# A change to a kernel

A Trainium2 kernel in raw Bass. Each change is traced through the code before it is run; then its result is given, and at the end why.

## The inputs

From the reference program:

~~~python
kernel_name = 'mk_macaron_d1_jaxref_r8_faab82'
_drawn_inputs = setup_inputs
def setup_inputs(seed: int=0):
    np.random.seed(seed)
    _w = jnp.asarray
    def _L0_attn_setup():
        import jax, jax.numpy as jnp
        import numpy as np
        B, S, D = (2, 256, 256)
        H, HD = (16, 128)
        NEG_INF = -1e+30
        def _rope_tables(seq_len, head_dim):
            freqs = 1.0 / 10000.0 ** (np.arange(0, head_dim, 2, dtype=np.float32) / head_dim)
            pos = np.arange(seq_len, dtype=np.float32)
            ang = np.outer(pos, freqs)
            return (jnp.asarray(np.cos(ang)), jnp.asarray(np.sin(ang)))
        def _apply_rope(x, cos, sin):
            x1 = x[..., 0::2]
            x2 = x[..., 1::2]
            rx1 = x1 * cos - x2 * sin
            rx2 = x1 * sin + x2 * cos
            return jnp.stack([rx1, rx2], axis=-1).reshape(x.shape)
        key = jax.random.key(seed)
        ks = jax.random.split(key, 5)
        scale = 1.0 / np.sqrt(D)
        return {'x': jax.random.normal(ks[0], (B, S, D), dtype=jnp.float32), 'Wq': jax.random.normal(ks[1], (D, H * HD), dtype=jnp.float32) * scale, 'Wk': jax.random.normal(ks[2], (D, H * HD), dtype=jnp.float32) * scale, 'Wv': jax.random.normal(ks[3], (D, H * HD), dtype=jnp.float32) * scale, 'Wo': jax.random.normal(ks[4], (H * HD, D), dtype=jnp.float32) * scale}
    _L0_attn_in = _L0_attn_setup()
    def _L0_ffn_setup():
        import jax, jax.numpy as jnp
        import numpy as np
        NUM_EXPERTS = 4
        key = jax.random.key(seed)
        k1, k2, k3 = jax.random.split(key, 3)
        B, N, H = (8, 256, 256)
        E = NUM_EXPERTS
        I = H * 4 // E
        x = jax.random.normal(k1, (B, N, H), dtype=jnp.float32)
        gate_up_proj = jax.random.normal(k2, (E, H, 2 * I), dtype=jnp.float32) * 0.02
        down_proj = jax.random.normal(k3, (E, I, H), dtype=jnp.float32) * 0.02
        return {'x': x, 'gate_up_proj': gate_up_proj, 'down_proj': down_proj}
    _L0_ffn_in = _L0_ffn_setup()
    _d = {'L0_attn_x': _L0_attn_in['x'], 'L0_attn_Wq': _L0_attn_in['Wq'], 'L0_attn_Wk': _L0_attn_in['Wk'], 'L0_attn_Wv': _L0_attn_in['Wv'], 'L0_attn_Wo': _L0_attn_in['Wo'], 'L0_ffn_gate_up_proj': _L0_ffn_in['gate_up_proj'], 'L0_ffn_down_proj': _L0_ffn_in['down_proj']}
    _x0 = _d['L0_attn_x']
    _d['L0_attn_x'] = jax.random.normal(jax.random.fold_in(jax.random.key(seed), 1), (4, 1024, 256), dtype=_x0.dtype)
    del _x0
    return _d
def setup_inputs(seed=0):
    import zlib
    import numpy as np
    out = dict(_drawn_inputs(seed))
    spreads = {}
    factors = {'L0_ffn_gate_up_proj': 3.498, 'L0_ffn_down_proj': 3.497}
    for name, (base, spread) in spreads.items():
        noise = np.random.default_rng([zlib.crc32(name.encode()), seed]).standard_normal(out[name].shape)
        drawn = base * np.exp(spread * noise) if base else spread * noise
        out[name] = jnp.asarray(drawn.astype(out[name].dtype))
    for name, factor in factors.items():
        out[name] = (out[name] * factor).astype(out[name].dtype)
    return out
~~~

## The kernel

This version passes the check below. Parts that the changes do not touch are left out, as marked.

~~~python
from contextlib import ExitStack
import concourse.bass as bass
import numpy as np
from concourse import mybir
ALU = mybir.AluOpType
ACT = mybir.ActivationFunctionType
AX = mybir.AxisListType
F32 = mybir.dt.float32
F32R = mybir.dt.float32r
P = 128
B, S, D = 4, 1024, 256
H, HD = 16, 128
E, I = 4, 256
EPS = 1e-5
NEG = -1e30
KT = D // P
CH = 512
NCH = S // CH
NT = S // P
PAIRS = H // 2
NPAIR = B * PAIRS
HALF = HD // 2
CTX_LO_DONE_CREDIT = 1
EXP_DONE_CREDIT = 3
INNER_DONE_CREDIT = 2
INNER_LO_CREDIT = 2
OUT_ADDED_CREDIT = 1
OUT_FILLED_CREDIT = 1
P_TURNED_CREDIT = 3
PT_LO_DONE_CREDIT = 2
STORED_CREDIT = 16
XNT_STORED_CREDIT = 32
Y_ADDED_CREDIT = 2
Y_DONE_CREDIT = 2
def passes(hi_a, lo_a, hi_b, lo_b):
    return (hi_a, hi_b), (hi_a, lo_b), (lo_a, hi_b)
def f(ap):
    return ap.bitcast(F32)
def ffn_stage(nc, tag, src, dst, gate_up, down, ident, xnt):
    post = xnt is not None
    with ExitStack() as ctx:
        def sb(name, shape, dt=F32):
            return ctx.enter_context(nc.sbuf_tensor(tag + name, shape, dt))
        def ps(name, shape):
            return ctx.enter_context(nc.psum_tensor(tag + name, shape, F32))
        def signal(name):
            return ctx.enter_context(nc.semaphore(tag + name))
# ... lines 48 to 59 left out
        xt_hi = sb("xt_hi", [P, KT, E, NCH, P], F32R)
        xt_lo = sb("xt_lo", [P, KT, E, NCH, P], F32R)
# ... lines 62 to 102 left out
        dve_own = signal("dve_own")
# ... lines 104 to 120 left out
            def batch(k, last):
                if not last:
                    sp.wait_ge(res_copied, k + 1)
                    sp.sem_inc(sp_own, 1)
                    sp.dma_start(x_in[:, :, :, :], src[k + 1].rearrange("(c p e) d -> p c e d", c=NCH, e=E)).then_inc(x_loaded, 16)
                sp.wait_ge(y_added, E * k + E + Y_ADDED_CREDIT)
                sp.sem_inc(sp_own, 1)
                sp.dma_start(dst[k].rearrange("(c p e) d -> p c e d", c=NCH, e=E), x_out[:, :, :, :]).then_inc(stored, 16)
                if post:
                    sp.wait_ge(turned_lo, groups * k + (8 if last else 12))
                    sp.sem_inc(sp_own, 1)
                    sp.dma_start(xnt[k, 0], f(xo_hi[:, :, :])).then_inc(xnt_stored, 16)
                    sp.dma_start(xnt[k, 1], f(xo_lo[:, :, :])).then_inc(xnt_stored, 16)
# ... lines 134 to 147 left out
            def batch(k, last):
                for e in range(E):
                    pool.wait_ge(inner_hi, E * k + e + 1)
                    pool.wait_ge(y_done, E * k + e - 1 + Y_DONE_CREDIT)
                    pool.tensor_tensor(in_lo[:, e % 2].rearrange("p a b -> p (a b)"), inner[:, e % 2],
                                       f(in_hi[:, e % 2].rearrange("p a b -> p (a b)")), ALU.subtract).then_inc(inner_lo, 1)
                    if e == 0 and not last:
                        root(norms * k + 1, 0)
                if post:
                    root(norms * k + (1 if last else 2), 1)
# ... lines 158 to 321 left out
            def batch(k, last):
                pe.wait_ge(turned_lo, groups * k + 4)
                gate_up_of(k, 0)
                gate_up_of(k, 1)
                down_of(k, 0)
                gate_up_of(k, 2)
                down_of(k, 1)
                gate_up_of(k, 3)
                down_of(k, 2)
                if not last:
                    turn_in(norms * k + 1, groups * k + 4)
                down_of(k, 3)
                if post:
                    turn_out(norms * k + (1 if last else 2), groups * k + (4 if last else 8))
# ... lines 336 to 341 left out
STEPS = 2 * NT
def chunks(s):
    h, i = divmod(s, NT)
    first = 12 * h + (i if i < 4 else 4 + 2 * (i - 4))
    return [(first + c, c, min(CH, P * (i + 1) - CH * c)) for c in range(i // 4 + 1)]
NCHUNK = sum(len(chunks(s)) for s in range(STEPS))
QKV_FILLS = {3 + n: f for n, f in enumerate([("q", 0), ("q", 1), ("q", 2), ("q", 3), ("k", 0), ("k", 1), ("k", 2),
                                             ("k", 3), ("v", 0), ("v", 1), ("v", 2), ("v", 3)])}
OUT_FILLS = {0: 0, 1: 1, 4: 2, 5: 3, 8: 4, 9: 5, 12: 6, 13: 7}
FILLS = []
for _s in range(STEPS):
    if _s in QKV_FILLS:
        FILLS.append(QKV_FILLS[_s])
    if _s in OUT_FILLS:
        FILLS.append(("o", OUT_FILLS[_s]))
WEIGHTS = [(0, "q"), (3, "k"), (6, "o"), (7, "v")]
W_INDEX = {w: n for n, (_, w) in enumerate(WEIGHTS)}
RDEN_BEFORE = 1
W_BEFORE = 3
def bank(kind, idx, m):
    if isinstance(m, int) and m == 0:
        return idx % 2
    return FILLS.index((kind, idx)) % 2
def attention_stage(nc, src, dst, xnt, wq, wk, wv, wo, rope, mask, ident):
    with ExitStack() as ctx:
        def sb(name, shape, dt=F32):
            return ctx.enter_context(nc.sbuf_tensor(name, shape, dt))
        def ps(name, shape):
            return ctx.enter_context(nc.psum_tensor(name, shape, F32))
        def signal(name):
            return ctx.enter_context(nc.semaphore(name))
# ... lines 373 to 375 left out
        xt_hi = sb("xt_hi", [P, KT, S], F32R)
        xt_lo = sb("xt_lo", [P, KT, S], F32R)
        x = sb("x", [P, NT, D])
        cs = sb("cs", [P, 4, 2, 256])
        msk = sb("msk", [P, P])
# ... lines 381 to 384 left out
        qk_raw = sb("qk_raw", [P, 2, 2, S])
        qk_hi = sb("qk_hi", [P, 2, 2, S], F32R)
        qk_lo = sb("qk_lo", [P, 2, 2, S], F32R)
# ... lines 388 to 395 left out
        part_max = sb("part_max", [P, 2, 4])
        neg_max = sb("neg_max", [P, 4])
# ... lines 398 to 400 left out
        ps_s = ps("ps_s", [P, 3, CH])
        ps_t = ps("ps_t", [P, 2, CH])
        ps_c = ps("ps_c", [P, CH])
        ps_f = ps("ps_f", [P, 2, CH])
        const_in = signal("const_in")
        raw_in = {w: signal(f"raw_in_{w}") for w in "qkvo"}
        q_scaled = signal("q_scaled")
        w_hi_done = signal("w_hi_done")
        w_lo_done = signal("w_lo_done")
        xt_in = signal("xt_in")
        x_in = [signal(f"x_in{c}") for c in range(2)]
        x_out = [signal(f"x_out{c}") for c in range(2)]
        zeroed = signal("zeroed")
        qk_filled = signal("qk_filled")
        v_filled = signal("v_filled")
        out_filled = signal("out_filled")
        prod_done = signal("prod_done")
        rot_done = signal("rot_done")
        parted = signal("parted")
        shifted = [signal(f"shifted{g}") for g in range(4)]
        qk_hi_done = signal("qk_hi_done")
        qk_lo_done = signal("qk_lo_done")
# ... lines 423 to 425 left out
        scored = signal("scored")
        part_done = signal("part_done")
        max_done = signal("max_done")
        exp_done = signal("exp_done")
        p_turned = signal("p_turned")
# ... lines 431 to 439 left out
        dve_own = signal("dve_own")
        def batches(eng, body):
            with eng.Fori(0, B) as b:
                body(b * PAIRS, b, "first")
                with eng.Fori(1, PAIRS - 1) as p:
                    body(b * PAIRS + p, b, "middle")
                body(b * PAIRS + PAIRS - 1, b, "last")
        def weight_view(t, w):
            return t[:, :, :].rearrange("p k (two f) -> p k two f", two=2) if w in "qk" else t[:, :, :]
        def raw_view(w):
            return raw[w][:, :, :].rearrange("p k (f two) -> p k two f", two=2) if w in "qk" else raw[w][:, :, :]
        block = ctx.enter_context(nc.Block())
        @block.sync
        def _(sp):
            w_dram = {"q": wq, "k": wk, "v": wv}
            def load_raw(w, pair):
                if w == "o":
                    view = wo[bass.ds(pair * 2 * HD, 2 * HD), :].rearrange("(h p) d -> p h d", p=P)
                else:
                    view = w_dram[w][:, bass.ds(pair * 2 * HD, 2 * HD)].rearrange("(k p) n -> p k n", p=P)
                sp.dma_start(raw[w][:, :, :], view).then_inc(raw_in[w], 16)
            def load_xt(batch):
                sp.dma_start(f(xt_hi[:, :, :]), xnt[batch, 0]).then_inc(xt_in, 16)
                sp.dma_start(f(xt_lo[:, :, :]), xnt[batch, 1]).then_inc(xt_in, 16)
            def shift(m, g):
                sp.wait_ge(rot_done, 8 * m + 2 * g + 2)
                sp.sem_inc(sp_own, 1)
                kind, cols = g // 2, slice(CH * (g % 2), CH * (g % 2) + CH)
                sp.dma_start(qk_raw[HALF:P, kind, 1, cols], qk_raw[HALF:P, kind, 0, cols]).then_inc(parted, 16)
                sp.dma_start(qk_raw[0:HALF, kind, 1, cols], rot2[HALF:P, g % 2]).then_inc(shifted[g], 16)
                sp.wait_ge(parted, 16 * (4 * m + g + 1))
                sp.sem_inc(sp_own, 1)
                sp.dma_start(qk_raw[HALF:P, kind, 0, cols], rot2[0:HALF, g % 2]).then_inc(shifted[g], 16)
            def rows(t, b, c):
                return t[b].rearrange("(t p) d -> p t d", p=P)[:, 4 * c:4 * c + 4]
            def turn_over_x(n, b, c, store):
                sp.wait_ge(out_added, 8 * n + 2 * c + 2 + OUT_ADDED_CREDIT)
                sp.sem_inc(sp_own, 1)
                if store:
                    sp.dma_start(rows(dst, b - 1, c), x[:, 4 * c:4 * c + 4]).then_inc(x_out[c], 16)
                    sp.wait_ge(x_out[c], 16 * b)
                    sp.sem_inc(sp_own, 1)
                sp.dma_start(x[:, 4 * c:4 * c + 4], rows(src, b, c)).then_inc(x_in[c], 16)
            def body(n, b, p, kind, store=True):
                def next_raw(w, at):
                    sp.wait_ge(w_lo_done, W_BEFORE + 4 * n + W_INDEX[w] + 1)
                    sp.sem_inc(sp_own, 1)
                    load_raw(w, (p + at) % PAIRS)
                if kind == "last":
                    sp.wait_ge(v_filled, 4 * n + 4)
                    sp.sem_inc(sp_own, 1)
                    load_xt((b + 1) % B)
                next_raw("q", 2)
                if kind == "first":
                    turn_over_x(n, b, 0, store)
                next_raw("k", 2)
                shift(n + 1, 0)
                if kind == "first":
                    turn_over_x(n, b, 1, store)
                shift(n + 1, 1)
                next_raw("o", 1)
                next_raw("v", 2)
                shift(n + 1, 2)
                shift(n + 1, 3)
            def batch(b, store):
                body(b * PAIRS, b, 0, "first", store)
                with sp.Fori(1, PAIRS - 1) as p:
                    body(b * PAIRS + p, b, p, "middle")
                body(b * PAIRS + PAIRS - 1, b, PAIRS - 1, "last")
# ... lines 509 to 511 left out
            sp.dma_start(cs[:, :, :, :], rope).then_inc(const_in, 16)
            sp.dma_start(msk[:, :], mask).then_inc(const_in, 16)
            sp.dma_start(idn[:, :], ident).then_inc(const_in, 16)
            load_raw("o", 0)
            for n, w in enumerate("qkv"):
                sp.wait_ge(w_lo_done, n + 1)
                load_raw(w, 1)
            for g in range(4):
                shift(0, g)
            batch(0, False)
            with sp.Fori(1, B) as b:
                batch(b, True)
            for c in range(2):
                sp.wait_ge(out_added, 8 * NPAIR + 2 * c + 2 + OUT_ADDED_CREDIT)
                sp.dma_start(rows(dst, B - 1, c), x[:, 4 * c:4 * c + 4]).then_inc(x_out[c], 16)
            for c in range(2):
                sp.wait_ge(x_out[c], 16 * B)
            for w in "qkvo":
                sp.wait_ge(raw_in[w], 16 * (NPAIR + (1 if w == "o" else 2)))
        @block.gpsimd
        def _(pool):
            def weight_lo(w, count, used, n_used):
                pool.wait_ge(w_hi_done, count)
                if used is not None:
                    pool.wait_ge(used, n_used)
                pool.tensor_tensor(weight_view(w_lo[w], w), raw_view(w), weight_view(f(w_hi[w][:, :, :]), w),
                                   ALU.subtract).then_inc(w_lo_done, 1)
            def rotate(m, idx):
                kind, t = divmod(idx, 4)
                g = idx // 2
                cols = slice(256 * t, 256 * t + 256)
                pool.wait_ge(prod_done, 8 * m + idx + 1)
                if idx % 2 == 0:
                    before = 32 * (m + 1) if g >= 2 else 32 * m
                    if not (isinstance(before, int) and before == 0):
                        pool.wait_ge(shifted[(g + 2) % 4], before)
                pool.tensor_tensor(qk_raw[:, kind, 0, cols], prod_a[:, idx % 2, 0], prod_a[:, idx % 2, 1], ALU.subtract)
                pool.tensor_tensor(rot2[:, g % 2, 256 * (t % 2):256 * (t % 2) + 256], prod_b[:, idx % 2, 0],
                                   prod_b[:, idx % 2, 1], ALU.add).then_inc(rot_done, 1)
            def qk_low(m, h, kind):
                pool.wait_ge(qk_hi_done, 4 * m + 2 * h + kind + 1)
                pool.tensor_tensor(qk_lo[:, kind, h], qk_raw[:, kind, h], f(qk_hi[:, kind, h]),
                                   ALU.subtract).then_inc(qk_lo_done, 1)
            def v_low(m, h):
                pool.wait_ge(v_hi_done, 2 * m + h + 1)
                cols = slice(HD * h, HD * h + HD)
                pool.tensor_tensor(v_lo[:, :, cols], v_raw[:, :, cols], f(v_hi[:, :, cols]),
                                   ALU.subtract).then_inc(v_lo_done, 1)
            def body(n, b, kind_of_body):
                for s in range(STEPS):
                    if s == 0:
                        qk_low(n, 1, 0)
                    if s == 1:
                        qk_low(n, 1, 1)
                    if s == 2:
                        v_low(n, 0)
                    if s == 3:
                        pool.wait_ge(qk_lo_done, 4 * n + 4)
                    if 3 <= s < 11:
                        rotate(n + 1, s - 3)
                    if s == 5:
                        v_low(n, 1)
                    if s in (12, 13):
                        qk_low(n + 1, 0, s - 12)
                    for idx, (step, w) in enumerate(WEIGHTS):
                        if step == s:
                            used, count = {"q": (qk_filled, 8 * n + 4), "k": (qk_filled, 8 * n + 8),
                                           "v": (v_filled, 4 * n + 4), "o": (out_filled, 8 * n + 4)}[w]
                            weight_lo(w, W_BEFORE + 4 * n + idx + 1, used, count)
            pool.memset(f(pt_hi[1][:, :, :]), 0.0).then_inc(zeroed, 1)
            pool.memset(f(v_lo[:, :, HD:]), 0.0).then_inc(zeroed, 1)
            for n, w in enumerate("qkv"):
                weight_lo(w, n + 1, None, 0)
            for idx in range(8):
                rotate(0, idx)
            for kind in range(2):
                qk_low(0, 0, kind)
            batches(pool, body)
        @block.scalar
        def _(act):
            def v_copy(m, idx):
                act.wait_ge(v_filled, 4 * m + idx + 1)
                act.activation(v_raw[:, 2 * idx:2 * idx + 2].rearrange("p t d -> p (t d)"), ps_f[:, bank("v", idx, m)],
                               ACT.Copy).then_inc(v_raw_done, 1)
            def qk_high(m, h, kind, n_scored):
                act.wait_ge(rot_done, 8 * m + 4 * kind + 4)
                for g in (2 * kind, 2 * kind + 1):
                    act.wait_ge(shifted[g], 32 * (m + 1))
                if n_scored is not None:
                    act.wait_ge(scored, n_scored)
                act.activation(qk_hi[:, kind, h], qk_raw[:, kind, h], ACT.Copy).then_inc(qk_hi_done, 1)
            def v_high(m, h, sig, n):
                act.wait_ge(v_raw_done, 4 * m + 4)
                act.wait_ge(sig, n)
                cols = slice(HD * h, HD * h + HD)
                act.activation(v_hi[:, :, cols], v_raw[:, :, cols], ACT.Copy).then_inc(v_hi_done, 1)
            def exps(n, s, slot_used=True):
                act.wait_ge(max_done, STEPS * n + s + 1)
                if slot_used:
                    before = chunks(s - 2)[-1][0] if s >= 2 else chunks(s - 2 + STEPS)[-1][0] - NCHUNK
                    act.wait_ge(p_turned, NCHUNK * n + before + 1 + P_TURNED_CREDIT)
                h, i = divmod(s, NT)
                for ci, c, k in chunks(s):
                    act.activation(probs[:, s % 2, CH * c:CH * c + k], ps_s[:, ci % 3, 0:k], ACT.Exp,
                                   bias=neg_max[:, s % 4:s % 4 + 1],
                                   accum_out=den[:, h, i, c:c + 1]).then_inc(exp_done, 1)
# ... lines 618 to 622 left out
            def ctx_high(n, k):
                act.wait_ge(pv_done, 4 * n + k + 1)
                act.wait_ge(out_filled, 8 * n + 2 * k + 2 + OUT_FILLED_CREDIT)
                act.activation(ctx_hi[:, :], ps_c[:, :], ACT.Copy).then_inc(ctx_hi_done, 1)
            def body(n, b, kind_of_body):
                for s in range(STEPS):
                    if s in QKV_FILLS and QKV_FILLS[s][0] == "v":
                        if QKV_FILLS[s][1] == 0:
                            act.wait_ge(v_lo_done, 2 * n + 2)
                        v_copy(n + 1, QKV_FILLS[s][1])
                    for ci, c, k in chunks(s):
                        pt_high(n, s, ci, c, k)
                    if s + 1 < STEPS:
                        exps(n, s + 1)
                    else:
                        exps(n + 1, 0)
                    if s % 4 == 3:
                        ctx_high(n, s // 4)
                    for step, w in WEIGHTS:
                        if step == s:
                            if w == "q":
                                act.wait_ge(q_scaled, n + 2)
                                act.wait_ge(qk_filled, 8 * n + 4)
                            else:
                                act.wait_ge(raw_in[w], 16 * n + (16 if w == "o" else 32))
                                used, count = {"k": (qk_filled, 8 * n + 8), "v": (v_filled, 4 * n + 4),
                                               "o": (out_filled, 8 * n + 4)}[w]
                                act.wait_ge(used, count)
                            act.activation(weight_view(w_hi[w], w), raw_view(w), ACT.Copy).then_inc(w_hi_done, 1)
                    if s in (0, 1):
                        qk_high(n, 1, s, NCHUNK * n + 1)
                    if s == 2:
                        v_high(n, 0, p_turned, NCHUNK * n + 1)
                    if s == 5:
                        v_high(n, 1, pv_done, 4 * n + 1)
                    if s in (12, 13):
                        qk_high(n + 1, 0, s - 12, NCHUNK * n + NCHUNK // 2)
            act.sem_inc(exp_done, EXP_DONE_CREDIT)
            for w in "qkv":
                if w == "q":
                    act.wait_ge(q_scaled, 1)
                else:
                    act.wait_ge(raw_in[w], 16)
                act.activation(weight_view(w_hi[w], w), raw_view(w), ACT.Copy).then_inc(w_hi_done, 1)
            for idx in range(4):
                v_copy(0, idx)
            for kind in range(2):
                qk_high(0, 0, kind, None)
            exps(0, 0, False)
            batches(act, body)
            for k in range(1):
                ctx_high(NPAIR, 0)
        @block.vector
        def _(dve):
            def scale_q(m):
                dve.wait_ge(raw_in["q"], 16 * (m + 1))
                dve.tensor_scalar(raw["q"][:, :, :], raw["q"][:, :, :], float(1.0 / np.sqrt(HD)), None,
                                  ALU.mult).then_inc(q_scaled, 1)
            def products(m, idx):
                kind, t = divmod(idx, 4)
                pair = ps_f[:, bank("qk"[kind], t, m)].rearrange("p (a n) -> p a n", a=2)
                dve.wait_ge(qk_filled, 8 * m + idx + 1)
                before = 8 * m + idx - 1
                if not (isinstance(before, int) and before <= 0):
                    dve.wait_ge(rot_done, before)
                dve.tensor_tensor(prod_a[:, idx % 2], pair, cs[:, t], ALU.mult)
                dve.tensor_tensor(prod_b[:, idx % 2], pair, cs[:, t, ::-1], ALU.mult).then_inc(prod_done, 1)
            parts = [0]
            for s in range(STEPS):
                i = s % NT
                parts.append(parts[-1] + (1 if i == 0 else 2 if i <= 4 else 3))
            def maxima(n, s):
                i = s % NT
                at = 0
                done = (0 if isinstance(n, int) and n == 0 else parts[STEPS] * n) + parts[s]
                for ci, c, k in chunks(s):
                    dve.wait_ge(scored, NCHUNK * n + ci + 1)
                    diagonal = c == i // 4
                    if diagonal:
                        dve.sem_inc(dve_own, 1)
                        own = ps_s[:, ci % 3, k - P:k]
                        dve.tensor_tensor_reduce(own, own, msk[:, :], 1.0, -3e38, ALU.add, ALU.max,
                                                 part_max[:, s % 2, at:at + 1]).then_inc(part_done, 1)
                        at += 1
                        k -= P
                    if k:
                        dve.tensor_reduce(part_max[:, s % 2, at:at + 1], ps_s[:, ci % 3, 0:k], AX.X, ALU.max)\
                           .then_inc(part_done, 1)
                        at += 1
                dve.wait_ge(part_done, done + at)
                dve.tensor_reduce(neg_max[:, s % 4:s % 4 + 1], part_max[:, s % 2, 0:at], AX.X, ALU.max,
                                  negate=True).then_inc(max_done, 1)
            def pt_low(n, s, ci, c, k):
                i = s % NT
                at = (slice(4 * c, 4 * c + k // P), slice(P * (i % 4), P * (i % 4) + P))
                dve.wait_ge(pt_hi_done, NCHUNK * n + ci + 1)
                dve.tensor_tensor(pt_lo[i // 4][:, at[0], at[1]], ps_t[:, ci % 2, 0:k].rearrange("p (j q) -> p j q", q=P),
                                  f(pt_hi[i // 4][:, at[0], at[1]]), ALU.subtract).then_inc(pt_lo_done, 1)
            def ctx_low(n, k):
                dve.wait_ge(ctx_hi_done, 4 * n + k + 1)
# ... lines 723 to 734 left out
            def add_out(n, w, kind):
                h = 1 if w < 4 else 0
                dve.wait_ge(out_filled, 8 * n + w + 1 + OUT_FILLED_CREDIT)
                for u in range(2):
                    t = 4 * (w // 2 % 2) + 2 * (w % 2) + u
                    last = dve.scalar_tensor_tensor(out=x[:, t], in0=ps_f[:, bank("o", w, n), D * u:D * u + D],
                                                    scalar=rden[:, h, t:t + 1], in1=x[:, t], op0=ALU.mult, op1=ALU.add)
                last.then_inc(out_added, 1)
            def body(n, b, kind_of_body):
                for s in range(STEPS):
                    if s == 0:
                        scale_q(n + 1)
                    if s in QKV_FILLS and QKV_FILLS[s][0] != "v":
                        kind, t = QKV_FILLS[s]
                        products(n + 1, 4 * "qk".index(kind) + t)
                    work = chunks(s)
                    pt_low(n, s, *work[0])
                    if s + 1 < STEPS:
                        maxima(n, s + 1)
                    else:
                        maxima(n + 1, 0)
                    if len(work) > 1:
                        pt_low(n, s, *work[1])
                    if s in OUT_FILLS:
# ... lines 759 to 776 left out
            dve.wait_ge(const_in, 48)
            for idx in range(8):
                products(0, idx)
            maxima(0, 0)
            batches(dve, body)
            add_out(NPAIR, 0, None)
            add_out(NPAIR, 1, None)
# ... lines 784 to 787 left out
        def _(pe):
            def bank_free(n, kind, idx):
                at = FILLS.index((kind, idx)) - 2
                before, j = FILLS[at]
                back = 1 if at < 0 else 0
                if before == "o":
                    pe.wait_ge(out_added, 8 * (n - back) + j + 1 + OUT_ADDED_CREDIT)
                elif before == "v":
                    pe.wait_ge(v_raw_done, 4 * (n + 1 - back) + j + 1)
                else:
                    pe.wait_ge(prod_done, 8 * (n + 1 - back) + 4 * "qk".index(before) + j + 1)
            def fill(m, kind, idx):
                out = ps_f[:, bank(kind, idx, m)]
                if kind == "v":
# ... lines 802 to 855 left out
            def body(n, b, kind_of_body):
                for s in range(STEPS):
                    h, i = divmod(s, NT)
                    m, nxt = (n, s + 1) if s + 1 < STEPS else (n + 1, 0)
                    if s == STEPS - 1:
                        pe.wait_ge(qk_lo_done, 4 * m + 2)
                    if s == NT - 1:
                        pe.wait_ge(qk_lo_done, 4 * n + 4)
                    scores(m, nxt, 0)
                    if s in QKV_FILLS:
                        kind, idx = QKV_FILLS[s]
                        if kind == "q" and idx == 0 and kind_of_body == "last":
                            pe.wait_ge(xt_in, 32 * b + 64)
                        if idx == 0:
                            pe.wait_ge(w_lo_done, W_BEFORE + 4 * n + W_INDEX[kind] + 1)
                        bank_free(n, kind, idx)
                        fill(n + 1, kind, idx)
                    if i == 0:
                        pe.wait_ge(ctx_lo_done, 4 * n + 2 * h + CTX_LO_DONE_CREDIT)
                        pe.wait_ge(pt_lo_done, NCHUNK * n + 12 * h + PT_LO_DONE_CREDIT)
                    if i == 4:
                        pe.wait_ge(ctx_lo_done, 4 * n + 2 * h + 1 + CTX_LO_DONE_CREDIT)
# ... lines 878 to 895 left out
                        turn(n, s, 1)
            pe.sem_inc(out_filled, OUT_FILLED_CREDIT)
            pe.sem_inc(p_turned, P_TURNED_CREDIT)
            pe.wait_ge(xt_in, 32)
            order = [(kind, idx) for kind in "qkv" for idx in range(4)]
            for at, (kind, idx) in enumerate(order):
                if idx == 0:
                    pe.wait_ge(w_lo_done, "qkv".index(kind) + 1)
                if at >= 2:
                    before, j = order[at - 2]
                    if before == "v":
                        pe.wait_ge(v_raw_done, j + 1)
                    else:
                        pe.wait_ge(prod_done, 4 * "qk".index(before) + j + 1)
                fill(0, kind, idx)
            pe.wait_ge(const_in, 48)
            pe.wait_ge(qk_lo_done, 2)
            scores(0, 0, 0)
            pe.wait_ge(v_raw_done, 4)
# ... lines 915 to 937 left out
_INS = ['L0_attn_x', 'L0_attn_Wq', 'L0_attn_Wk', 'L0_attn_Wv', 'L0_attn_Wo', 'L0_ffn_gate_up_proj', 'L0_ffn_down_proj']
def macaron(nc, x, wq, wk, wv, wo, gate_up, down, rope, mask, ident, out):
    x1 = nc.dram_tensor("x1", [B, S, D], F32).ap()
    x2 = nc.dram_tensor("x2", [B, S, D], F32).ap()
    xnt = nc.dram_tensor("xnt", [B, 2, P, KT * S], F32).ap().rearrange("b h p (k t) -> b h p k t", k=KT)
# ... lines 943 to 945 left out
def kernel(**inputs):
# ... lines 947 to 952 left out
    for name, value in [(name, inputs[name]) for name in _INS] + list(constants().items()):
        a = _np.ascontiguousarray(value)
        arrays[f"in_{name}_dram"] = a
        args.append(nc.dram_tensor(f"in_{name}_dram", a.shape, _mybir.dt.from_np(a.dtype), kind="ExternalInput").ap())
    args.append(nc.dram_tensor("out_0_dram", (B, S, D), F32, kind="ExternalOutput").ap())
# ... lines 958 to 961 left out
~~~

## The check

Each version is built for the chip and then run in the instruction-level simulator with its race detector on. The run must end, and the outputs must be finite and agree with the reference within bounds. A version can fail by a data race, a semaphore race, a deadlock, NaN or inf, wrong values, a read of memory that it has not written, or a refusal by the build. The simulator fills memory that was never written with NaN and refuses most reads of bytes that still belong to an earlier tile.

## Change 1, to the kernel above

~~~diff
--- before.py
+++ after.py
@@ -345,8 +345,9 @@
     first = 12 * h + (i if i < 4 else 4 + 2 * (i - 4))
     return [(first + c, c, min(CH, P * (i + 1) - CH * c)) for c in range(i // 4 + 1)]
 NCHUNK = sum(len(chunks(s)) for s in range(STEPS))
-QKV_FILLS = {3 + n: f for n, f in enumerate([("q", 0), ("q", 1), ("q", 2), ("q", 3), ("k", 0), ("k", 1), ("k", 2),
-                                             ("k", 3), ("v", 0), ("v", 1), ("v", 2), ("v", 3)])}
+QK_ORDER = [("q", 0), ("q", 1), ("k", 0), ("k", 1), ("q", 2), ("q", 3), ("k", 2), ("k", 3)]
+QKV_ORDER = QK_ORDER + [("v", 0), ("v", 1), ("v", 2), ("v", 3)]
+QKV_FILLS = dict(zip((2, 3, 4, 5, 6, 7, 10, 11, 12, 13, 14, 15), QKV_ORDER))
 OUT_FILLS = {0: 0, 1: 1, 4: 2, 5: 3, 8: 4, 9: 5, 12: 6, 13: 7}
 FILLS = []
 for _s in range(STEPS):
@@ -354,10 +355,14 @@
         FILLS.append(QKV_FILLS[_s])
     if _s in OUT_FILLS:
         FILLS.append(("o", OUT_FILLS[_s]))
-WEIGHTS = [(0, "q"), (3, "k"), (6, "o"), (7, "v")]
+WEIGHTS = [(1, "v"), (6, "o"), (8, "q"), (12, "k")]
 W_INDEX = {w: n for n, (_, w) in enumerate(WEIGHTS)}
+W_FIRST = ["q", "k", "v", "q", "k"]
+W_BEFORE = len(W_FIRST)
+QK_SPLITS = [(0, 0, 1, 0, 0), (1, 0, 1, 1, 0), (3, 0, 1, 0, 1), (6, 0, 1, 1, 1),
+             (8, 1, 0, 0, 0), (9, 1, 0, 1, 0), (13, 1, 0, 0, 1), (14, 1, 0, 1, 1)]
+QK_BEFORE = 4
 RDEN_BEFORE = 1
-W_BEFORE = 3
 def bank(kind, idx, m):
     if isinstance(m, int) and m == 0:
         return idx % 2
@@ -407,7 +412,7 @@
         q_scaled = signal("q_scaled")
         w_hi_done = signal("w_hi_done")
         w_lo_done = signal("w_lo_done")
-        xt_in = signal("xt_in")
+        xt_in = [signal(f"xt_in{half}") for half in range(2)]
         x_in = [signal(f"x_in{c}") for c in range(2)]
         x_out = [signal(f"x_out{c}") for c in range(2)]
         zeroed = signal("zeroed")
@@ -459,12 +464,14 @@
                     view = w_dram[w][:, bass.ds(pair * 2 * HD, 2 * HD)].rearrange("(k p) n -> p k n", p=P)
                 sp.dma_start(raw[w][:, :, :], view).then_inc(raw_in[w], 16)
             def load_xt(batch):
-                sp.dma_start(f(xt_hi[:, :, :]), xnt[batch, 0]).then_inc(xt_in, 16)
-                sp.dma_start(f(xt_lo[:, :, :]), xnt[batch, 1]).then_inc(xt_in, 16)
+                for half in range(2):
+                    toks = slice(CH * half, CH * half + CH)
+                    sp.dma_start(f(xt_hi[:, :, toks]), xnt[batch, 0][:, :, toks]).then_inc(xt_in[half], 16)
+                    sp.dma_start(f(xt_lo[:, :, toks]), xnt[batch, 1][:, :, toks]).then_inc(xt_in[half], 16)
             def shift(m, g):
                 sp.wait_ge(rot_done, 8 * m + 2 * g + 2)
                 sp.sem_inc(sp_own, 1)
-                kind, cols = g // 2, slice(CH * (g % 2), CH * (g % 2) + CH)
+                kind, cols = g % 2, slice(CH * (g // 2), CH * (g // 2) + CH)
                 sp.dma_start(qk_raw[HALF:P, kind, 1, cols], qk_raw[HALF:P, kind, 0, cols]).then_inc(parted, 16)
                 sp.dma_start(qk_raw[0:HALF, kind, 1, cols], rot2[HALF:P, g % 2]).then_inc(shifted[g], 16)
                 sp.wait_ge(parted, 16 * (4 * m + g + 1))
@@ -489,18 +496,18 @@
                     sp.wait_ge(v_filled, 4 * n + 4)
                     sp.sem_inc(sp_own, 1)
                     load_xt((b + 1) % B)
-                next_raw("q", 2)
+                next_raw("v", 2)
                 if kind == "first":
                     turn_over_x(n, b, 0, store)
-                next_raw("k", 2)
                 shift(n + 1, 0)
                 if kind == "first":
                     turn_over_x(n, b, 1, store)
                 shift(n + 1, 1)
                 next_raw("o", 1)
-                next_raw("v", 2)
                 shift(n + 1, 2)
+                next_raw("q", 3)
                 shift(n + 1, 3)
+                next_raw("k", 3)
             def batch(b, store):
                 body(b * PAIRS, b, 0, "first", store)
                 with sp.Fori(1, PAIRS - 1) as p:
@@ -513,11 +520,14 @@
             sp.dma_start(msk[:, :], mask).then_inc(const_in, 16)
             sp.dma_start(idn[:, :], ident).then_inc(const_in, 16)
             load_raw("o", 0)
-            for n, w in enumerate("qkv"):
+            for n, w in enumerate(W_FIRST[:3]):
                 sp.wait_ge(w_lo_done, n + 1)
                 load_raw(w, 1)
             for g in range(4):
                 shift(0, g)
+            for n, w in enumerate(W_FIRST[3:]):
+                sp.wait_ge(w_lo_done, 3 + n + 1)
+                load_raw(w, 2)
             batch(0, False)
             with sp.Fori(1, B) as b:
                 batch(b, True)
@@ -527,7 +537,7 @@
             for c in range(2):
                 sp.wait_ge(x_out[c], 16 * B)
             for w in "qkvo":
-                sp.wait_ge(raw_in[w], 16 * (NPAIR + (1 if w == "o" else 2)))
+                sp.wait_ge(raw_in[w], 16 * (NPAIR + {"q": 3, "k": 3, "v": 2, "o": 1}[w]))
         @block.gpsimd
         def _(pool):
             def weight_lo(w, count, used, n_used):
@@ -537,10 +547,12 @@
                 pool.tensor_tensor(weight_view(w_lo[w], w), raw_view(w), weight_view(f(w_hi[w][:, :, :]), w),
                                    ALU.subtract).then_inc(w_lo_done, 1)
             def rotate(m, idx):
-                kind, t = divmod(idx, 4)
                 g = idx // 2
+                kind, t = "qk".index(QK_ORDER[idx][0]), QK_ORDER[idx][1]
                 cols = slice(256 * t, 256 * t + 256)
                 pool.wait_ge(prod_done, 8 * m + idx + 1)
+                if idx % 2 == 0 and not isinstance(m, int):
+                    pool.wait_ge(qk_lo_done, QK_BEFORE + 8 * (m - 1) + g + 1)
                 if idx % 2 == 0:
                     before = 32 * (m + 1) if g >= 2 else 32 * m
                     if not (isinstance(before, int) and before == 0):
@@ -548,9 +560,10 @@
                 pool.tensor_tensor(qk_raw[:, kind, 0, cols], prod_a[:, idx % 2, 0], prod_a[:, idx % 2, 1], ALU.subtract)
                 pool.tensor_tensor(rot2[:, g % 2, 256 * (t % 2):256 * (t % 2) + 256], prod_b[:, idx % 2, 0],
                                    prod_b[:, idx % 2, 1], ALU.add).then_inc(rot_done, 1)
-            def qk_low(m, h, kind):
-                pool.wait_ge(qk_hi_done, 4 * m + 2 * h + kind + 1)
-                pool.tensor_tensor(qk_lo[:, kind, h], qk_raw[:, kind, h], f(qk_hi[:, kind, h]),
+            def qk_low(count, h, kind, half):
+                toks = slice(CH * half, CH * half + CH)
+                pool.wait_ge(qk_hi_done, count)
+                pool.tensor_tensor(qk_lo[:, kind, h, toks], qk_raw[:, kind, h, toks], f(qk_hi[:, kind, h, toks]),
                                    ALU.subtract).then_inc(qk_lo_done, 1)
             def v_low(m, h):
                 pool.wait_ge(v_hi_done, 2 * m + h + 1)
@@ -559,33 +572,29 @@
                                    ALU.subtract).then_inc(v_lo_done, 1)
             def body(n, b, kind_of_body):
                 for s in range(STEPS):
-                    if s == 0:
-                        qk_low(n, 1, 0)
-                    if s == 1:
-                        qk_low(n, 1, 1)
+                    for j, (step, _, h, kind, half) in enumerate(QK_SPLITS):
+                        if step == s:
+                            qk_low(QK_BEFORE + 8 * n + j + 1, h, kind, half)
+                    if s in QKV_FILLS and QKV_FILLS[s][0] != "v":
+                        rotate(n + 1, QK_ORDER.index(QKV_FILLS[s]))
                     if s == 2:
                         v_low(n, 0)
-                    if s == 3:
-                        pool.wait_ge(qk_lo_done, 4 * n + 4)
-                    if 3 <= s < 11:
-                        rotate(n + 1, s - 3)
                     if s == 5:
                         v_low(n, 1)
-                    if s in (12, 13):
-                        qk_low(n + 1, 0, s - 12)
                     for idx, (step, w) in enumerate(WEIGHTS):
                         if step == s:
-                            used, count = {"q": (qk_filled, 8 * n + 4), "k": (qk_filled, 8 * n + 8),
-                                           "v": (v_filled, 4 * n + 4), "o": (out_filled, 8 * n + 4)}[w]
+                            used, count = {"v": (v_filled, 4 * n + 4), "o": (out_filled, 8 * n + 4 + OUT_FILLED_CREDIT),
+                                           "q": (qk_filled, 8 * n + 14), "k": (qk_filled, 8 * n + 16)}[w]
                             weight_lo(w, W_BEFORE + 4 * n + idx + 1, used, count)
             pool.memset(f(pt_hi[1][:, :, :]), 0.0).then_inc(zeroed, 1)
             pool.memset(f(v_lo[:, :, HD:]), 0.0).then_inc(zeroed, 1)
-            for n, w in enumerate("qkv"):
-                weight_lo(w, n + 1, None, 0)
-            for idx in range(8):
-                rotate(0, idx)
-            for kind in range(2):
-                qk_low(0, 0, kind)
+            for n, w in enumerate(W_FIRST):
+                if n == 3:
+                    for idx in range(8):
+                        rotate(0, idx)
+                    for j in range(4):
+                        qk_low(j + 1, 0, j % 2, j // 2)
+                weight_lo(w, n + 1, qk_filled if n >= 3 else None, 8)
             batches(pool, body)
         @block.scalar
         def _(act):
@@ -593,13 +602,14 @@
                 act.wait_ge(v_filled, 4 * m + idx + 1)
                 act.activation(v_raw[:, 2 * idx:2 * idx + 2].rearrange("p t d -> p (t d)"), ps_f[:, bank("v", idx, m)],
                                ACT.Copy).then_inc(v_raw_done, 1)
-            def qk_high(m, h, kind, n_scored):
-                act.wait_ge(rot_done, 8 * m + 4 * kind + 4)
-                for g in (2 * kind, 2 * kind + 1):
-                    act.wait_ge(shifted[g], 32 * (m + 1))
+            def qk_high(m, h, kind, half, n_scored):
+                g = 2 * half + kind
+                toks = slice(CH * half, CH * half + CH)
+                act.wait_ge(rot_done, 8 * m + 2 * g + 2)
+                act.wait_ge(shifted[g], 32 * (m + 1))
                 if n_scored is not None:
                     act.wait_ge(scored, n_scored)
-                act.activation(qk_hi[:, kind, h], qk_raw[:, kind, h], ACT.Copy).then_inc(qk_hi_done, 1)
+                act.activation(qk_hi[:, kind, h, toks], qk_raw[:, kind, h, toks], ACT.Copy).then_inc(qk_hi_done, 1)
             def v_high(m, h, sig, n):
                 act.wait_ge(v_raw_done, 4 * m + 4)
                 act.wait_ge(sig, n)
@@ -630,48 +640,48 @@
                         if QKV_FILLS[s][1] == 0:
                             act.wait_ge(v_lo_done, 2 * n + 2)
                         v_copy(n + 1, QKV_FILLS[s][1])
+                    m, nxt = (n, s + 1) if s + 1 < STEPS else (n + 1, 0)
+                    if len(chunks(nxt)) == 1:
+                        exps(m, nxt)
                     for ci, c, k in chunks(s):
                         pt_high(n, s, ci, c, k)
-                    if s + 1 < STEPS:
-                        exps(n, s + 1)
-                    else:
-                        exps(n + 1, 0)
+                    if len(chunks(nxt)) > 1:
+                        exps(m, nxt)
                     if s % 4 == 3:
                         ctx_high(n, s // 4)
                     for step, w in WEIGHTS:
                         if step == s:
                             if w == "q":
-                                act.wait_ge(q_scaled, n + 2)
-                                act.wait_ge(qk_filled, 8 * n + 4)
+                                act.wait_ge(q_scaled, n + 3)
                             else:
-                                act.wait_ge(raw_in[w], 16 * n + (16 if w == "o" else 32))
-                                used, count = {"k": (qk_filled, 8 * n + 8), "v": (v_filled, 4 * n + 4),
-                                               "o": (out_filled, 8 * n + 4)}[w]
-                                act.wait_ge(used, count)
+                                act.wait_ge(raw_in[w], 16 * n + {"v": 32, "o": 16, "k": 48}[w])
+                            used, count = {"v": (v_filled, 4 * n + 4), "o": (out_filled, 8 * n + 4 + OUT_FILLED_CREDIT),
+                                           "q": (qk_filled, 8 * n + 14), "k": (qk_filled, 8 * n + 16)}[w]
+                            act.wait_ge(used, count)
                             act.activation(weight_view(w_hi[w], w), raw_view(w), ACT.Copy).then_inc(w_hi_done, 1)
-                    if s in (0, 1):
-                        qk_high(n, 1, s, NCHUNK * n + 1)
+                    for step, ahead, h, kind, half in QK_SPLITS:
+                        if step == s:
+                            qk_high(n + ahead, h, kind, half, NCHUNK * n + (NCHUNK // 2 if ahead else 1))
                     if s == 2:
-                        v_high(n, 0, p_turned, NCHUNK * n + 1)
+                        v_high(n, 0, p_turned, NCHUNK * n + 1 + P_TURNED_CREDIT)
                     if s == 5:
                         v_high(n, 1, pv_done, 4 * n + 1)
-                    if s in (12, 13):
-                        qk_high(n + 1, 0, s - 12, NCHUNK * n + NCHUNK // 2)
             act.sem_inc(exp_done, EXP_DONE_CREDIT)
-            for w in "qkv":
+            for n, w in enumerate(W_FIRST):
+                if n == 3:
+                    for idx in range(4):
+                        v_copy(0, idx)
+                    for j in range(4):
+                        qk_high(0, 0, j % 2, j // 2, None)
+                    act.wait_ge(qk_filled, 8)
                 if w == "q":
-                    act.wait_ge(q_scaled, 1)
+                    act.wait_ge(q_scaled, 1 + n // 3)
                 else:
-                    act.wait_ge(raw_in[w], 16)
+                    act.wait_ge(raw_in[w], 16 + 16 * (n // 3))
                 act.activation(weight_view(w_hi[w], w), raw_view(w), ACT.Copy).then_inc(w_hi_done, 1)
-            for idx in range(4):
-                v_copy(0, idx)
-            for kind in range(2):
-                qk_high(0, 0, kind, None)
             exps(0, 0, False)
             batches(act, body)
-            for k in range(1):
-                ctx_high(NPAIR, 0)
+            ctx_high(NPAIR, 0)
         @block.vector
         def _(dve):
             def scale_q(m):
@@ -679,8 +689,8 @@
                 dve.tensor_scalar(raw["q"][:, :, :], raw["q"][:, :, :], float(1.0 / np.sqrt(HD)), None,
                                   ALU.mult).then_inc(q_scaled, 1)
             def products(m, idx):
-                kind, t = divmod(idx, 4)
-                pair = ps_f[:, bank("qk"[kind], t, m)].rearrange("p (a n) -> p a n", a=2)
+                kind, t = QK_ORDER[idx]
+                pair = ps_f[:, bank(kind, t, m)].rearrange("p (a n) -> p a n", a=2)
                 dve.wait_ge(qk_filled, 8 * m + idx + 1)
                 before = 8 * m + idx - 1
                 if not (isinstance(before, int) and before <= 0):
@@ -691,27 +701,26 @@
             for s in range(STEPS):
                 i = s % NT
                 parts.append(parts[-1] + (1 if i == 0 else 2 if i <= 4 else 3))
-            def maxima(n, s):
+            def part_maxima(n, s, which):
                 i = s % NT
-                at = 0
-                done = (0 if isinstance(n, int) and n == 0 else parts[STEPS] * n) + parts[s]
-                for ci, c, k in chunks(s):
-                    dve.wait_ge(scored, NCHUNK * n + ci + 1)
-                    diagonal = c == i // 4
-                    if diagonal:
-                        dve.sem_inc(dve_own, 1)
-                        own = ps_s[:, ci % 3, k - P:k]
-                        dve.tensor_tensor_reduce(own, own, msk[:, :], 1.0, -3e38, ALU.add, ALU.max,
-                                                 part_max[:, s % 2, at:at + 1]).then_inc(part_done, 1)
-                        at += 1
-                        k -= P
-                    if k:
-                        dve.tensor_reduce(part_max[:, s % 2, at:at + 1], ps_s[:, ci % 3, 0:k], AX.X, ALU.max)\
-                           .then_inc(part_done, 1)
-                        at += 1
-                dve.wait_ge(part_done, done + at)
-                dve.tensor_reduce(neg_max[:, s % 4:s % 4 + 1], part_max[:, s % 2, 0:at], AX.X, ALU.max,
-                                  negate=True).then_inc(max_done, 1)
+                ci, c, k = chunks(s)[which]
+                at = which
+                dve.wait_ge(scored, NCHUNK * n + ci + 1)
+                if c == i // 4:
+                    dve.sem_inc(dve_own, 1)
+                    own = ps_s[:, ci % 3, k - P:k]
+                    dve.tensor_tensor_reduce(own, own, msk[:, :], 1.0, -3e38, ALU.add, ALU.max,
+                                             part_max[:, s % 2, at:at + 1]).then_inc(part_done, 1)
+                    at += 1
+                    k -= P
+                if k:
+                    dve.tensor_reduce(part_max[:, s % 2, at:at + 1], ps_s[:, ci % 3, 0:k], AX.X, ALU.max)\
+                       .then_inc(part_done, 1)
+                    at += 1
+                if c == i // 4:
+                    dve.wait_ge(part_done, (parts[STEPS] * n if not isinstance(n, int) else 0) + parts[s] + at)
+                    dve.tensor_reduce(neg_max[:, s % 4:s % 4 + 1], part_max[:, s % 2, 0:at], AX.X, ALU.max,
+                                      negate=True).then_inc(max_done, 1)
             def pt_low(n, s, ci, c, k):
                 i = s % NT
                 at = (slice(4 * c, 4 * c + k // P), slice(P * (i % 4), P * (i % 4) + P))
@@ -742,17 +751,16 @@
                 last.then_inc(out_added, 1)
             def body(n, b, kind_of_body):
                 for s in range(STEPS):
-                    if s == 0:
-                        scale_q(n + 1)
+                    m, nxt = (n, s + 1) if s + 1 < STEPS else (n + 1, 0)
+                    if s == 7:
+                        scale_q(n + 2)
+                    part_maxima(m, nxt, 0)
                     if s in QKV_FILLS and QKV_FILLS[s][0] != "v":
-                        kind, t = QKV_FILLS[s]
-                        products(n + 1, 4 * "qk".index(kind) + t)
+                        products(n + 1, QK_ORDER.index(QKV_FILLS[s]))
                     work = chunks(s)
                     pt_low(n, s, *work[0])
-                    if s + 1 < STEPS:
-                        maxima(n, s + 1)
-                    else:
-                        maxima(n + 1, 0)
+                    if len(chunks(nxt)) > 1:
+                        part_maxima(m, nxt, 1)
                     if len(work) > 1:
                         pt_low(n, s, *work[1])
                     if s in OUT_FILLS:
@@ -777,7 +785,8 @@
             dve.wait_ge(const_in, 48)
             for idx in range(8):
                 products(0, idx)
-            maxima(0, 0)
+            scale_q(1)
+            part_maxima(0, 0, 0)
             batches(dve, body)
             add_out(NPAIR, 0, None)
             add_out(NPAIR, 1, None)
@@ -795,7 +804,7 @@
                 elif before == "v":
                     pe.wait_ge(v_raw_done, 4 * (n + 1 - back) + j + 1)
                 else:
-                    pe.wait_ge(prod_done, 8 * (n + 1 - back) + 4 * "qk".index(before) + j + 1)
+                    pe.wait_ge(prod_done, 8 * (n + 1 - back) + QK_ORDER.index((before, j)) + 1)
             def fill(m, kind, idx):
                 out = ps_f[:, bank(kind, idx, m)]
                 if kind == "v":
@@ -857,17 +866,19 @@
                 for s in range(STEPS):
                     h, i = divmod(s, NT)
                     m, nxt = (n, s + 1) if s + 1 < STEPS else (n + 1, 0)
+                    if s == 3:
+                        pe.wait_ge(qk_lo_done, QK_BEFORE + 8 * n)
+                    if s in (7, 11):
+                        pe.wait_ge(qk_lo_done, QK_BEFORE + 8 * n + (2 if s == 7 else 4))
                     if s == STEPS - 1:
-                        pe.wait_ge(qk_lo_done, 4 * m + 2)
-                    if s == NT - 1:
-                        pe.wait_ge(qk_lo_done, 4 * n + 4)
+                        pe.wait_ge(qk_lo_done, QK_BEFORE + 8 * n + 6)
                     scores(m, nxt, 0)
                     if s in QKV_FILLS:
                         kind, idx = QKV_FILLS[s]
-                        if kind == "q" and idx == 0 and kind_of_body == "last":
-                            pe.wait_ge(xt_in, 32 * b + 64)
+                        if kind == "q" and idx in (0, 2) and kind_of_body == "last":
+                            pe.wait_ge(xt_in[idx // 2], 32 * b + 64)
                         if idx == 0:
-                            pe.wait_ge(w_lo_done, W_BEFORE + 4 * n + W_INDEX[kind] + 1)
+                            pe.wait_ge(w_lo_done, {"q": 4 * n + 4, "k": 4 * n + 5, "v": W_BEFORE + 4 * n + 1}[kind])
                         bank_free(n, kind, idx)
                         fill(n + 1, kind, idx)
                     if i == 0:
@@ -896,8 +907,9 @@
                         turn(n, s, 1)
             pe.sem_inc(out_filled, OUT_FILLED_CREDIT)
             pe.sem_inc(p_turned, P_TURNED_CREDIT)
-            pe.wait_ge(xt_in, 32)
-            order = [(kind, idx) for kind in "qkv" for idx in range(4)]
+            for half in range(2):
+                pe.wait_ge(xt_in[half], 32)
+            order = QKV_ORDER
             for at, (kind, idx) in enumerate(order):
                 if idx == 0:
                     pe.wait_ge(w_lo_done, "qkv".index(kind) + 1)
@@ -906,7 +918,7 @@
                     if before == "v":
                         pe.wait_ge(v_raw_done, j + 1)
                     else:
-                        pe.wait_ge(prod_done, 4 * "qk".index(before) + j + 1)
+                        pe.wait_ge(prod_done, QK_ORDER.index((before, j)) + 1)
                 fill(0, kind, idx)
             pe.wait_ge(const_in, 48)
             pe.wait_ge(qk_lo_done, 2)
~~~

### Trace

**Step 1. Hunks in order.**
- Tables: `QK_ORDER`, `QKV_FILLS` at steps 2-7 and 10-15, `WEIGHTS` (v1, o6, q8, k12), `W_BEFORE` 3→5, `QK_SPLITS`.
- `xt_in` becomes two semaphores, and `load_xt` moves 512-token halves.
- `shift`: `g` now means (half, kind). SP reorders `next_raw`, loads q and k one pair further ahead, and changes its tail counts.
- Pool: `rotate` waits on `qk_lo_done`, `qk_low` works by halves, and the weight counts change.
- ACT: halves in `qk_high`, `exps` before `pt_high` for one-chunk steps, weight waits, credits.
- DVE: `scale_q` two ahead, `products` by `QK_ORDER`, `maxima` split in two.
- PE: waits on `qk_lo_done`, `xt_in`, `w_lo_done`, `prod_done`.

**Step 2. ps_f banks.** FILLS by index is o0, o1, q0, q1, k0, o2, k1, o3, q2, q3, o4, o5, k2, k3, v0, o6, v1, o7, v2, v3. There are 20 entries, so parity carries from body to body. v0, v1 and v2 all sit in bank 0. Does v1 overwrite v0 unread? `bank_free` takes index 16-2=14, which is v0, and waits for `v_raw_done` on it. o0 looks back to v2 with value 4n+3, and o1 to v3 with 4n+4. In the prologue `idx % 2` alternates over `QKV_ORDER`, and v2 and v3 end in banks 0 and 1, where o0 and o1 expect them. `products` and `v_copy` use the same `bank` call. Every occupant waits for its predecessor in that bank.

**Step 3. Weight counts.** The prologue leaves `w_lo_done` at 5 (q, k, v, q, k). Body n adds v at 4n+6, o at 4n+7, q at 4n+8, k at 4n+9. PE waits 4n+4 for q: at n=0 that is the second prologue q; at n=1 it is 8, body 0's q. For k, 4n+5 gives 5, then 9. For v, 4n+6. All name the weight of pair n+1. Can w_hi[q] be overwritten early? `qk_filled, 8*n+14` is position 6 of pair n+1, which is q3, filled at step 7; 8n+16 is k3, at step 11. The overwrites stand at steps 8 and 12, so they neither race nor wait on later PE work.

**Step 4. Raw loads.** q and k are loaded three times before body 0, v twice, o once. ACT waits for k at 16n+48, load n+2; v at 16n+32, load n+1; o at 16n+16. `scale_q(n + 2)` waits 16(n+3). In the last body that is 16(NPAIR+2), while SP reaches NPAIR+3 loads. `next_raw` waits for the matching `w_lo_done`, so the in-place scaling and both readers precede the DMA. Pair offsets 3, 3, 2 and 1 agree with the loads made ahead. Prologue `q_scaled` 2 comes from the added `scale_q(1)`, which needs SP's second q load after `w_lo_done` 1. The first `scale_q(0)` is in left-out lines.

**Step 5. rotate, rot2, shift.** g0 is q0,q1; g1 is k0,k1; g2 is q2,q3; g3 is k2,k3. `kind, cols = g % 2, ... g // 2` picks exactly those columns. The rot2 slot is `g % 2`, and its former user is `(g+2)%4`, still waited for at 32m or 32(m+1). Can `rotate(n+1, ...)` destroy qk_raw of pair n? Its h=0 reads ended in body n-1's splits. Its h=1 splits are j=0..3 in the order (q,0), (k,0), (q,1), (k,1), the same order as g, and `QK_BEFORE + 8*(m-1) + g + 1` covers j=g. `qk_lo_done` also implies ACT's `qk_hi` read. SP's writes follow through `rot_done`. The odd idx has the same half and inherits the wait.

**Step 6. qk_hi and qk_lo consumers.** Score step 8 (issued at s=7) needs h1 half 0: count 4+8n+2. Step 12 (s=11): count 4+8n+4. Next step 0 (s=15): count 4+8n+6, h0 half 0. Step 4 (s=3): 4+8n, the previous body's last splits, or the prologue's 4. Prologue `scores(0,0,0)` waits 2, which now means q and k of half 0, enough for tokens 0-127. Overwrites wait for `scored`: 24n+12 is the end of h0, and 24n+1 follows all h1 scores of the previous pair. The Trainium skill's TensorE page says matmuls complete in program order, so those counts cover the earlier reads.

**Step 7. xt halves.** `v_filled` 4n+4 ends pair n's use before the reload. Each half gains 32 per batch, so 32b+64 is the full count. q0,q1,k0,k1 use tokens 0-511, and q2 waits for the second half before q2,q3,k2,k3 and every v. The DMA page's rule that only the full count means landed data is kept. The column choice inside `fill` is partly left out; `products` and `rotate` index 256-token blocks consistently.

**Step 8. DVE split maxima.** For i=0, part_max uses slot 0; for i=1..3, slots 0,1; for i=4, chunk 0 writes slot 0 and the diagonal writes slot 1; for i=5..7, slots 0,1,2. The counts 1, 2, 2, 3 match `parts`. Only the diagonal chunk emits `max_done`, after a `part_done` wait that covers all parts. That wait closes the same-engine read-after-write that the VectorE page warns about.

**Step 9. ACT against DVE order.** At s=7 ACT runs `exps(8)` before `pt_high(7, ...)`. Could DVE be stuck in `pt_low(7)` first? No: `part_maxima(m, nxt, 0)` stands ahead of it. For two-chunk successors ACT does `pt_high` first, while DVE does part 0, `pt_low` 0, part 1, `pt_low` 1. PE's chunk bank needs the exp from three chunks back: chunk 12 needs chunk 9, of step 6, done in ACT's step 5. The probs slot wait names step s-2's last turn plus 3 for the credit, unchanged by the move.

**Step 10. Deadlock across Pool and SP.** Pool at s=6 waits for ACT's k half-1 high, then rotates idx 4 with `shifted[0]`. SP issued shift 0 before `turn_over_x(..., 1)`, which needs o3 added at about step 5; nothing up to then needs shift 1. `next_raw("o")` needs Pool's step 6, and shift 2 needs idx 5 (s=7). Rotate idx 6 at s=10 needs `shifted[1]`, already issued. `next_raw("q")` needs Pool's step 8, whose split uses `shifted[0]`. ACT's split at s=13 needs shift 2, at s=14 shift 3; SP reaches shift 3 after step 8's weight and idx 7 at s=11. DVE's `rot_done` wait asks only for rotations up to idx-2. The prologue has rotates and splits before weights 4 and 5 on Pool and splits before them on ACT, and SP performs its shifts before waiting for 4. No cycle appears.

**Step 11. Credits.** `out_filled` 8n+4+1 and `p_turned` 24n+1+3 are stricter than before: o3 is issued at step 5 and the first turn at step 0, ahead of their waiters at 6 and 2. Left-out parts of `body` hold the context, out-weight and reciprocal waits; no claim is made there.

**Step 12. Forecast.** No failing place was found. The riskiest new access is `rotate` writing qk_raw for pair n+1 at step 2 while half of h=1 of the previous pair is still to be split; the `qk_lo_done` wait in `rotate` closes it. The remaining risk lies in the left-out PE lines. A pass is expected.

Verdict before the run: it passes the check (chance of passing: 85 in 100).

### Result

The version passed the check.

## Why change 1 passed

A near version deadlocked:

~~~text
DeadlockException: Deadlock detected!
simulate(): machine quiescent with 50 timeline(s) still parked — deadlock:
  core 0 I-1110: parked on SemWait { wait: SyncWait { sync_type: semaphore, id: 136, ant_name: Some("w_lo_done"), wait_mode: sem_ge_imm, wait_value: Some(4), wait_reg: None }, receive_overhead_ns: 0 }
  core 0 I-1738: parked on SemWait { wait: SyncWait { sync_type: semaphore, id: 150, ant_name: Some("shifted0"), wait_mode: sem_ge_imm, wait_value: Some(32), wait_reg: None }, receive_overhead_ns: 35 }
[cut]
~~~

From that version to this one:

~~~diff
--- before.py
+++ after.py
@@ -521,9 +521,12 @@
             sp.dma_start(idn[:, :], ident).then_inc(const_in, 16)
             load_raw("o", 0)
-            for n, w in enumerate(W_FIRST):
+            for n, w in enumerate(W_FIRST[:3]):
                 sp.wait_ge(w_lo_done, n + 1)
-                load_raw(w, 1 + n // 3)
+                load_raw(w, 1)
             for g in range(4):
                 shift(0, g)
+            for n, w in enumerate(W_FIRST[3:]):
+                sp.wait_ge(w_lo_done, 3 + n + 1)
+                load_raw(w, 2)
             batch(0, False)
             with sp.Fori(1, B) as b:
~~~

The prologue is where this change could most easily have closed a cycle. Five weights are now split there. Pool reaches the fourth `weight_lo` only after `rotate(0, idx)` for all eight indices and the four `qk_low` calls. `rotate(0, 4)` has g = 2 and waits for `shifted[0]` at 32. ACT's first `qk_high` also waits for `shifted[0]` at 32*(0+1), and `qk_low` waits for that ACT work. Only SP's `shift(0, 0)` raises that semaphore to 32.

In this version SP's first loop is `W_FIRST[:3]`. It waits for `w_lo_done` only up to 3, and those three splits precede every rotation. The four shifts follow, and then the waits for 4 and 5.

The near version looped over all of `W_FIRST` first. SP therefore waited for `w_lo_done` 4 ahead of every shift, which is the first parked wait in the message. The second, `shifted0` at 32, is likely ACT's `qk_high` or Pool's `rotate(0, 4)`; the message names no engine, and both carry that value. Either one withholds the fourth split.

The deciding rule comes from the code: SP meets its waits in program order, so a wait must not stand ahead of the DMA that its own increment depends on. The message confirms the cycle.

On a chip. No chip run of this version is shown, and a pass in the simulator leaves that open.

The trace in hindsight. Step 10 decided it: "SP performs its shifts before waiting for 4" is the very order that the near version lacks, though the step gives it one sentence and does not spell out the cycle. The recounts hold: `w_lo_done` 5 after the prologue, `shifted[0]` at 32 for idx 4, bank 0 for v0, v1 and v2, and chunk 12 waiting on chunk 9 of step 6. Step 4's load totals rest partly on left-out SP lines, and steps 7 and 11 on left-out parts of `fill` and `body`. The pass settles those doubts for the simulator only.

To carry over. When a prologue splits or prefetches more items than before, follow each new in-order wait on the DMA-issuing queue and check that none stands ahead of a DMA which the awaited increment itself needs through other engines.
